# Rescheduling one gate product of the last batch into the closing group, with matching fill shares and a rewritten final output combination

A Trainium2 kernel in Tile, reviewed for correctness before it was run.

## The reference

~~~python
import numpy as np
import jax
import jax.numpy as jnp
def _softmax(x, axis=-1):
    return jax.nn.softmax(x, axis=axis)
def _gelu(x):
    return jax.nn.gelu(x, approximate=True)
def _silu(x):
    return jax.nn.silu(x)
def _sigmoid(x):
    return jax.nn.sigmoid(x)
def _layernorm(x, axis=-1, eps=1e-05):
    m = jnp.mean(x, axis=axis, keepdims=True)
    v = jnp.var(x, axis=axis, keepdims=True)
    return (x - m) / jnp.sqrt(v + eps)
def _scatter_add(tgt, idx, src, axis=0):
    return tgt.at[idx].add(src)
def _segment_sum(src, seg, n):
    return jax.ops.segment_sum(src, seg, n)
kernel_name = 'mk_recurrent_d1_jaxref_r2_9a3359'
def setup_inputs(seed: int=0):
    np.random.seed(seed)
    _w = jnp.asarray
    def _L0_attn_setup():
        import jax, jax.numpy as jnp
        import numpy as np
        D_MODEL = 512
        N_HEADS = 16
        D_K = D_MODEL // N_HEADS
        WINDOW = 256
        NEG_INF = -1e+30
        key = jax.random.key(seed)
        ks = jax.random.split(key, 9)
        d = D_MODEL
        scale = 0.02
        return {'x': jax.random.normal(ks[0], (1, 1024, d), dtype=jnp.float32), 'Wq': jax.random.normal(ks[1], (d, d), dtype=jnp.float32) * scale, 'bq': jax.random.normal(ks[2], (d,), dtype=jnp.float32) * scale, 'Wk': jax.random.normal(ks[3], (d, d), dtype=jnp.float32) * scale, 'bk': jax.random.normal(ks[4], (d,), dtype=jnp.float32) * scale, 'Wv': jax.random.normal(ks[5], (d, d), dtype=jnp.float32) * scale, 'bv': jax.random.normal(ks[6], (d,), dtype=jnp.float32) * scale, 'Wo': jax.random.normal(ks[7], (d, d), dtype=jnp.float32) * scale, 'bo': jax.random.normal(ks[8], (d,), dtype=jnp.float32) * scale}
    _L0_attn_in = _L0_attn_setup()
    def _L0_ffn_setup():
        import jax, jax.numpy as jnp
        import numpy as np
        MAX_VAL = 100.0
        key = jax.random.key(seed)
        k1, k2, k3 = jax.random.split(key, 3)
        B, S, D_IN, D_OUT = (4, 4096, 512, 512)
        x = jax.random.normal(k1, (B, S, D_IN), dtype=jnp.float32)
        weights = jax.random.normal(k2, (D_OUT, D_IN), dtype=jnp.float32)
        scale = jnp.ones((D_OUT,), dtype=jnp.float32)
        bias = jax.random.normal(k3, (D_OUT,), dtype=jnp.float32)
        return {'x': x, 'weights': weights, 'scale': scale, 'bias': bias}
    _L0_ffn_in = _L0_ffn_setup()
    _d = {'L0_attn_x': _L0_attn_in['x'], 'L0_attn_Wq': _L0_attn_in['Wq'], 'L0_attn_bq': _L0_attn_in['bq'], 'L0_attn_Wk': _L0_attn_in['Wk'], 'L0_attn_bk': _L0_attn_in['bk'], 'L0_attn_Wv': _L0_attn_in['Wv'], 'L0_attn_bv': _L0_attn_in['bv'], 'L0_attn_Wo': _L0_attn_in['Wo'], 'L0_attn_bo': _L0_attn_in['bo'], 'L0_ffn_weights': _L0_ffn_in['weights'], 'L0_ffn_scale': _L0_ffn_in['scale'], 'L0_ffn_bias': _L0_ffn_in['bias']}
    _x0 = _d['L0_attn_x']
    _d['L0_attn_x'] = jax.random.normal(jax.random.fold_in(jax.random.key(seed), 1), (8, 1024, 512), dtype=_x0.dtype)
    del _x0
    return _d
def reference(L0_attn_x, L0_attn_Wq, L0_attn_bq, L0_attn_Wk, L0_attn_bk, L0_attn_Wv, L0_attn_bv, L0_attn_Wo, L0_attn_bo, L0_ffn_weights, L0_ffn_scale, L0_ffn_bias):
    def _L0_attn_ref(x, Wq, bq, Wk, bk, Wv, bv, Wo, bo):
        import jax, jax.numpy as jnp
        import numpy as np
        D_MODEL = 512
        N_HEADS = 16
        D_K = D_MODEL // N_HEADS
        WINDOW = 256
        NEG_INF = -1e+30
        B, L, D = x.shape
        H, dk, W = (N_HEADS, D_K, WINDOW)
        def proj(Wm, bm):
            y = jnp.einsum('bld,ed->ble', x, Wm) + bm
            return y.reshape(B, L, H, dk).transpose(0, 2, 1, 3)
        q = proj(Wq, bq)
        k = proj(Wk, bk)
        v = proj(Wv, bv)
        scores = jnp.einsum('bhid,bhjd->bhij', q, k) / jnp.sqrt(jnp.asarray(dk, x.dtype))
        if W < L:
            im = jnp.arange(L) % W
            tile_mask = im[:, None] >= im[None, :]
            scores = jnp.where(tile_mask, scores, NEG_INF)
        probs = jax.nn.softmax(scores, axis=-1)
        attn = jnp.einsum('bhij,bhjd->bhid', probs, v)
        out = attn.transpose(0, 2, 1, 3).reshape(B, L, D)
        out = jnp.einsum('bld,ed->ble', out, Wo) + bo
        return out
    def _L0_ffn_ref(x, weights, scale, bias):
        import jax, jax.numpy as jnp
        import numpy as np
        MAX_VAL = 100.0
        w = (weights >= 0.0).astype(x.dtype) * 2.0 - 1.0
        y = jnp.einsum('bsi,oi->bso', x, w)
        y = y * scale + bias
        y = jnp.clip(y, -MAX_VAL, MAX_VAL)
        return y
    x = L0_attn_x
    xn = _layernorm(x, axis=-1)
    s = _L0_attn_ref(xn, L0_attn_Wq, L0_attn_bq, L0_attn_Wk, L0_attn_bk, L0_attn_Wv, L0_attn_bv, L0_attn_Wo, L0_attn_bo)
    g = _silu(_L0_ffn_ref(xn, L0_ffn_weights, L0_ffn_scale, L0_ffn_bias))
    x = x + s * g
    return x
_drawn_inputs = setup_inputs
def setup_inputs(seed=0):
    import zlib
    import numpy as np
    out = dict(_drawn_inputs(seed))
    spreads = {'L0_ffn_scale': (1.0, 0.2)}
    factors = {'L0_attn_bq': 22.212, 'L0_attn_bk': 64.0, 'L0_ffn_bias': 3.253}
    for name, (base, spread) in spreads.items():
        noise = np.random.default_rng([zlib.crc32(name.encode()), seed]).standard_normal(out[name].shape)
        drawn = base * np.exp(spread * noise) if base else spread * noise
        out[name] = jnp.asarray(drawn.astype(out[name].dtype))
    for name, factor in factors.items():
        out[name] = (out[name] * factor).astype(out[name].dtype)
    return out
~~~

## The kernel before

This version passed the check below.

Parts that the change does not touch are left out, as marked.

~~~python
import math
from contextlib import ExitStack
import concourse.bass as bass
import concourse.tile as tile
from concourse import mybir
from concourse.masks import make_identity
from concourse._compat import with_exitstack
F32 = mybir.dt.float32
F32R = mybir.dt.float32r
BF16 = mybir.dt.bfloat16
AF = mybir.ActivationFunctionType
ALU = mybir.AluOpType
AX = mybir.AxisListType
P = 128
B = 8
L = 1024
D = 512
H = 16
DK = D // H
WINDOW = 256
NT = L // P
NC = D // P
NH = P // DK
HALF = 512
EPS = 1e-5
MAX_VAL = 100.0
MASKED = -1e30
LOWEST = -3.0e38
SCALE = 1.0 / math.sqrt(DK)
NW = L // WINDOW
MT = P // NW
assert MT == 32 and DK == 32 and NW == 4
S_QUADS = [
# ... lines 34 to 43 left out
T_QUADS = [
# ... lines 45 to 54 left out
NQ = len(T_QUADS)
assert NQ == len(S_QUADS)
FIRST = {1: 0, 0: 6}
LAST = {1: 6, 0: 8}
TOTAL = {1: 0, 0: 7}
# ... lines 60 to 76 left out
):
    nc = tc.nc
    PSUM = bass.MemoryType.PSUM
    def pool(name, bufs, **kw):
        return ctx.enter_context(tc.tile_pool(name=name, bufs=bufs, **kw))
# ... lines 82 to 85 left out
    vpool = pool("vpool", 12)
    qk = pool("qk", 3)
    heads = pool("heads", 6)
    probs = pool("probs", 2)
# ... lines 90 to 101 left out
    def bank(name, dtype=F32, n=512):
        return ps_t.tile([P, n], dtype, tag="bank", name=name)
    def temp(name):
        return tmp.tile([P, D], F32, tag="tmp", name=name)
# ... lines 106 to 108 left out
    def load_x(b, it, queue=nc.sync):
        where, tag = (vpool, "v") if (b, it // 4) == (0, 1) else (xpool, "x")
        t = where.tile([P, D], F32, tag=tag, name=f"x_{b}_{it}")
# ... lines 112 to 119 left out
    def chunks(where, tag, name):
        t = where.tile([P, NC, D], F32, tag=tag, name=name)
# ... lines 122 to 129 left out
    bias_c = const.tile([P, 3 * NC], F32, name="bias_c")
# ... lines 131 to 137 left out
    for name, src in (("fscale", fscale), ("fbias", fbias), ("bo", bo)):
        t = const.tile([P, D], F32, name=f"{name}_r")
        nc.sync.dma_start(t, src.partition_broadcast(P))
        rows[name] = t
    fetch_weight(
        "wo", wo,
        [heads.tile([P, 1, D], F32, tag="a0", name=f"wo_st_{o}") for o in range(NC)], [nc.sync],
    )
    ident = const.tile([P, P], F32, name="ident")
    make_identity(nc, ident)
    identb = const.tile([P, P], BF16, name="identb")
    neg_half = const.tile([P, 4], F32, name="neg_half")
    nc.gpsimd.memset(neg_half, -0.5)
    ones = const.tile([P, DK], F32, name="ones")
    nc.gpsimd.memset(ones, 1.0)
    neg1 = const.tile([P, P], BF16, name="neg1")
    nc.gpsimd.memset(neg1, -1.0)
    after = const.tile([P, P], BF16, name="after")
    place_of = const.tile([P, P], BF16, name="place_of")
# ... lines 157 to 165 left out
    def more_constants():
        nc.vector.tensor_copy(identb, ident)
        for h in range(NH):
            own = slice(h * MT, (h + 1) * MT)
            nc.vector.tensor_copy(
                stage[own, :].rearrange("r (m w) -> r m w", w=NW),
                ident[own, own].unsqueeze(2).to_broadcast([MT, MT, NW]),
            )
        nc.vector.tensor_copy(place_of, stage)
    class Work:
        def __init__(
# ... lines 177 to 186 left out
    def evacuate(dst, src):
        copies[0] += 1
        if copies[0] % 2:
            nc.vector.tensor_copy(dst, src)
        else:
            nc.scalar.copy(dst, src)
    def turn_weight(name):
        def turn(c):
            if c == 0:
                wT[name] = const.tile(
# ... lines 197 to 199 left out
            if name == "wk":
                if c == 0:
                    staged["quad"] = ps_q.tile([P, NH, 512], F32, tag="quad", name="wkT")
# ... lines 203 to 209 left out
            if name == "fw":
                sg = temp(f"sign_{c}")
                nc.vector.tensor_scalar(sg, ps, 0.0, 2.0, ALU.is_ge, ALU.mult)
                nc.vector.tensor_scalar(dst[:, c, :], sg, -1.0, None, ALU.add)
            elif name == "wo":
                nc.scalar.mul(dst[:, c, :], ps, 0.5)
                turned.add(("wo", c))
            elif name == "wk":
                staged["copy", c] = lambda: (
                    nc.vector.tensor_copy(dst[:, c, :], ps) if c % 2
                    else nc.scalar.copy(dst[:, c, :], ps)
                )
# ... lines 222 to 225 left out
    def norm_work(b, half):
        its = range(4 * half, 4 * half + 4)
        mv, rstd, shift_by = {}, {}, {}
        def stats(i, it):
            if i == 0:
                mv[0] = small.tile([P, 4, 2], F32, tag="mv", name=f"mv_{b}_{half}")
            st = small.tile([P, 6], F32, tag="st", name=f"st_{b}_{it}")
            nc.vector.bn_stats(st, xt[b, it])
            nc.vector.bn_aggr(mv[0][:, i, :], st)
        def scale(lo=0, hi=4):
            if lo == 0:
                rstd[0] = small.tile([P, 4], F32, tag="rstd", name=f"rstd_{b}_{half}")
            r = rstd[0][:, lo:hi]
            nc.gpsimd.tensor_scalar(r, mv[0][:, lo:hi, 1], EPS, None, ALU.add)
            nc.gpsimd.tensor_tensor(r, r, neg_half[:, lo:hi], ALU.pow)
            if b == 0:
                return
            shift_by[0] = small.tile([P, 4], F32, tag="nmr", name=f"nmr_{b}_{half}")
            scaled.add((b, half))
            nc.gpsimd.tensor_tensor(shift_by[0], mv[0][:, :, 0], rstd[0], ALU.mult)
            nc.gpsimd.tensor_scalar(shift_by[0], shift_by[0], -1.0, None, ALU.mult)
        def normalise(i, it):
            x = xt[b, it]
            normed.add((b, it))
            if b == 0:
                nc.vector.tensor_scalar(
                    x, x, mv[0][:, i, 0:1], rstd[0][:, i : i + 1], ALU.subtract, ALU.mult
                )
                return
# ... lines 255 to 257 left out
        def turn(i, it):
            if (b, half) not in xnT:
                xnT[b, half] = seq.tile([P, NC, HALF], F32, tag="xnT", name=f"xnT_{b}_{half}")
            turned.add((b, it))
            ps = bank(f"xnT_ps_{b}_{it}")
            x = xt.pop((b, it))
# ... lines 264 to 304 left out
    def values_work(b, it):
        def after(ps):
            vt[b, it] = vpool.tile([P, D], F32, tag="v", name=f"v_{b}_{it}")
# ... lines 308 to 315 left out
    def heads_work(b, g, half, which):
        w, bias, into = {"q": ("wq", bq_c, qt), "k": ("wk", bk_c, kt)}[which]
        def after(ps):
            if (b, g) not in into:
                into[b, g] = qk.tile([P, L], F32, tag=which, name=f"{which}_{b}_{g}")
# ... lines 321 to 334 left out
    def gate_work(b, it, plain=False):
        part, y, t = {}, {}, {}
        def split():
            src = xn_cols(b, it)
            for i in range(2):
                part[i] = parts.tile([P, NC, P], F32R, tag=f"x{i}", name=f"x{i}_{b}_{it}", bufs=2)
            nc.scalar.copy(part[0], src)
            nc.gpsimd.tensor_tensor(part[1], src, part[0].bitcast(F32), ALU.subtract)
        def after(ps):
            y[0] = temp(f"y_{b}_{it}")
            nc.vector.tensor_tensor(ps, ps, rows["fscale"], ALU.mult)
            nc.vector.tensor_tensor(y[0], ps, rows["fbias"], ALU.add)
            nc.gpsimd.tensor_scalar(y[0], y[0], MAX_VAL, -MAX_VAL, ALU.min, ALU.max)
        def squash():
            t[0] = temp(f"t_{b}_{it}")
            nc.scalar.activation(t[0], y[0], AF.Tanh, scale=0.5)
        def finish():
            nc.vector.scalar_tensor_tensor(t[0], t[0], 1.0, y[0], ALU.add, ALU.mult)
            if b not in gd:
                gd[b] = spill.tile([NT, P, D], F32, tag="g", name=f"g_{b}")
# ... lines 355 to 371 left out
        if plain:
            main = product(
                f"y_ps_{b}_{it}",
                [(lambda c=c: (xn_cols(b, it)[:, c, :], wT["fw"].bitcast(F32)[:, c, :]))
# ... lines 376 to 379 left out
            )
            return None, main, squash, finish
        halves = [
            Work(1.0, lambda: passes(0), edge=True, ready=lambda: bool(part), opens=True),
            Work(1.0, lambda: passes(1), ready=lambda: bool(hold), closes=True, slow=True),
        ]
        main = Work(
            2.0, both, lambda _: halves, edge=True, ready=lambda: bool(part),
            opens=True, closes=True, slow=True,
        )
        split = Work(0, split, ready=lambda: (b, it) in turned)
        return split, [main], squash, finish
    mt = const.tile([P, NT, P], BF16, name="mt")
    nc.gpsimd.memset(mt, 0.0)
    pm = const.tile([P, 2, NT, NH], F32, name="pm")
    nc.gpsimd.memset(pm, LOWEST)
    shift = {}
    def quad(name):
        return ps_q.tile([P, NH, 512], F32, tag="quad", name=name)
    def maxima_quad(b, g, n):
# ... lines 400 to 418 left out
        for i, lo, hi in S_QUADS[n]:
            w = hi - lo
            for h in range(NH):
                nc.tensor.matmul(
                    sc[:, h, at : at + w],
                    lhsT=qt[b, g][head_rows(h), i * P : (i + 1) * P],
                    rhs=kt[b, g][head_rows(h), lo:hi],
                    start=(at == 0 and not masked),
                    stop=True,
                    skip_group_check=True,
# ... lines 429 to 431 left out
        for i, lo, hi in S_QUADS[n]:
            w = hi - lo
            nc.vector.tensor_reduce(
                pm[:, 0 if lo == 0 else 1, i, :], sc[:, :, at : at + w], AX.X, ALU.max
            )
            at += w
    def shift_parts(half):
        its = slice(half * 4, half * 4 + 4)
        m = small.tile([P, 4, NH, 4], F32, tag="m", name="m", bufs=2)
        part = mt.rearrange("p i (h r) -> p i h r", h=NH)[:, its]
        both = pm.rearrange("p c i h -> p i h c")[:, its]
        def reduce(out, of, op=ALU.add, **kw):
            with nc.allow_low_precision(reason="parts of a maximum, together exact"):
                nc.vector.tensor_reduce(out, of, AX.X, op, **kw)
        reduce(m[:, :, :, 0], both, ALU.max)
        reduce(part[:, :, :, 0], both, ALU.max)
# ... lines 448 to 452 left out
    def shift_rows(b, g, half):
# ... lines 454 to 461 left out
        t = rows_p.tile([P, HALF], BF16, tag=f"shift{half}", name=f"shift_{b}_{g}_{half}")
# ... lines 463 to 471 left out
    def probs_quad(b, g, n):
# ... lines 473 to 508 left out
        if into:
            pt = total.tile([P, NH, HALF], F32, tag=f"total{into[0]}", name=f"p_{b}_{g}_{n}")
        else:
            pt = probs.tile([P, NH, HALF], F32, tag="p", name=f"p_{b}_{g}_{n}")
# ... lines 513 to 516 left out
    def attend_quad(b, g, n):
        segs, _ = segments(n)
        for k, (f, j, lo, w, at) in enumerate(segs):
            first = n == FIRST[f]
            if first:
                av[b, g, f] = ps_a.tile([P, HALF], F32, tag="av", name=f"av_{b}_{g}_{f}")
            for h in range(NH):
                nc.tensor.matmul(
                    av[b, g, f][head_rows(h), lo : lo + w],
                    lhsT=vt[b, j][:, g * P + h * DK : g * P + (h + 1) * DK],
                    rhs=pts[b, g, n][:, h, at : at + w],
                    start=first,
                    stop=(n == LAST[f] and all(s[0] != f for s in segs[k + 1 :])),
                    skip_group_check=True,
                )
    def add_probs(b, g, n, held=False):
        def add(f, m, lo, w, at):
            t, p = pts[b, g, TOTAL[f]], pts[b, g, m]
            n_at_once = max(HALF // w, 1)
            for h in range(0, NH, n_at_once):
                hs = slice(h, h + n_at_once)
                nc.gpsimd.tensor_tensor(
                    t[:, hs, lo : lo + w], t[:, hs, lo : lo + w], p[:, hs, at : at + w], ALU.add
                )
        for f, j, lo, w, at in segments(n)[0]:
            if n > TOTAL[f] and not held:
                add(f, n, lo, w, at)
        for f in (0, 1):
            if n == TOTAL[f] and held:
                for early in range(FIRST[f], n):
                    for f2, j, lo, w, at in segments(early)[0]:
                        if f2 == f:
                            add(f, early, lo, w, at)
    def keep_sum(b, g, f, ps):
        aT[b, g, f] = heads.tile([P, HALF], F32, tag=f"a{f}", name=f"aT_{b}_{g}_{f}")
        nc.scalar.copy(aT[b, g, f], ps)
    def sum_keys(b, g, f):
        ps = bank(f"sum_{b}_{g}_{f}")
        for h in range(NH):
            nc.tensor.matmul(
                ps[head_rows(h), :],
                lhsT=ones,
                rhs=pts[b, g, TOTAL[f]][:, h, :],
                start=True,
                stop=True,
                skip_group_check=True,
            )
        keep_sum(b, g, f, ps)
    sums = {}
    def sum_quad(b, g, n):
        segs, _ = segments(n)
        for k, (f, j, lo, w, at) in enumerate(segs):
            first = n == FIRST[f]
            last = n == LAST[f] and all(s[0] != f for s in segs[k + 1 :])
            if first:
                sums[f] = bank(f"sum_{b}_{g}_{f}")
            for h in range(NH):
                nc.tensor.matmul(
                    sums[f][head_rows(h), lo : lo + w],
                    lhsT=ones,
                    rhs=pts[b, g, n][:, h, at : at + w],
                    start=first,
                    stop=last,
                    skip_group_check=True,
                )
            if last:
                keep_sum(b, g, f, sums[f])
    def invert(b, g, f, part):
        r = aT[b, g, f][:, part * P : (part + 1) * P]
        nc.vector.reciprocal(r, r)
    def normalise_heads(b, g, f, part=None):
        cols = slice(0, HALF) if part is None else slice(part * P, (part + 1) * P)
        nc.vector.tensor_tensor(
            aT[b, g, f][:, cols], av[b, g, f][:, cols], aT[b, g, f][:, cols], ALU.mult
        )
    back = {}
    def output_work(b, it):
        def fetch():
            g = xres.tile([P, D], F32, tag="io", name=f"gb_{b}_{it}")
            nc.sync.dma_start(g, gd[b][it])
            where, tag = (xres, "io") if b + 1 < B else (xpool, "x")
            xr = where.tile([P, D], F32, tag=tag, name=f"xb_{b}_{it}")
            nc.sync.dma_start(xr, tokens(x, b, it))
            back[it] = g, xr
        def after(ps):
            gb, xr = back.pop(it)
            s = temp(f"s_{b}_{it}")
            nc.vector.tensor_tensor(ps, ps, rows["bo"], ALU.add)
            nc.vector.tensor_tensor(s, ps, gb, ALU.mult)
            nc.gpsimd.tensor_tensor(s, s, xr, ALU.add)
            nc.sync.dma_start(tokens(out, b, it), s)
        pairs = [
            (lambda g=g: (aT[b, g, it // 4][:, (it % 4) * P : (it % 4 + 1) * P], wT["wo"][:, g, :]))
            for g in range(NC)
        ]
        return fetch, product(f"o_ps_{b}_{it}", pairs, 0.86, after, lambda: it in back, True)
    def last_output(b, it):
        gb, xr = back.pop(it)
        s = temp(f"s_{b}_{it}")
        def ahead():
            nc.gpsimd.tensor_tensor(s, gb, rows["bo"], ALU.mult)
            nc.gpsimd.tensor_tensor(xr, xr, s, ALU.add)
        def rest():
            for part, queue in enumerate((nc.sync, nc.scalar)):
                at = slice(part * 256, part * 256 + 256)
                ps = bank(f"o_ps_{b}_{it}_{part}")
                for g in range(NC):
                    for h in range(NH):
                        cols = slice((it % 4) * P + h * DK, (it % 4) * P + (h + 1) * DK)
                        nc.tensor.matmul(
                            ps[head_rows(h), 0:256],
                            lhsT=aT[b, g, it // 4][:, cols],
                            rhs=wT["wo"][:, g, at],
                            start=(g == 0),
                            stop=(g == NC - 1),
                            skip_group_check=True,
                        )
                nc.vector.tensor_tensor(s[:, at], ps[:, 0:256], gb[:, at], ALU.mult)
                nc.vector.tensor_tensor(s[:, at], s[:, at], xr[:, at], ALU.add)
                queue.dma_start(tokens(out, b, it)[:, :, at], s[:, at])
        return ahead, rest
    def row_work():
        wide = []
        def spread():
            wide.append(temp("bvb").rearrange("p (c t) -> p c t", c=NC))
            nc.vector.tensor_copy(wide[0], bv_c.unsqueeze(2).to_broadcast([P, NC, P]))
        def after(ps):
            nc.vector.scalar_tensor_tensor(rows["bo"], rows["bo"], 0.5, ps, ALU.mult, ALU.add)
        return spread, product(
            "bo_ps", [(lambda c=c: (wide[0][:, c, :], wT["wo"][:, c, :])) for c in range(NC)], 0.86, after,
            lambda: bool(wide) and all(("wo", c) in turned for c in range(NC)), True,
        )
    STEADY = (
        "V4 G2 V5 q20 | V7 G3 V6 k20 q21 G4 k21",
        "O4 G5 O5 | q30 N0 k30 O6 q31 G6 k31 G7",
        "N1 O7 O0 | O1 k00' V0' q00' O2 O3 q01'",
        "k01' V1' | q11' G0' V2' k10' G1' V3' k11' q10'",
    )
    OPENING = (
        "V2 G0 V3 V4 G1 V5 V7 V6 G2 k20 q21 k21",
        "G3 q20 q30 N0 k30 | G4 q31 G5 k31 G6 V0'",
        "G7 N1 W0 V1' W1 | k00' W2 q00' W3 V2' V3' q01'",
        "k01' G0' | q11' k10' R G1' k11' q10'",
    )
    CLOSING = (
        "V4 V5 | q20 V7 V6 k20 q21 k21",
        "O4 O5 | q30 k30 O6 q31 O7 k31",
        "H2 O0 H3 O1 H4 O2 H5 O3 H6 H7 |",
        "-",
    )
    class Block:
        def __init__(self, at, main):
            self.at, self.main, self.head, self.tail = at, main, [], []
            self.early = False
        def work(self):
            def free(fns):
                return [fn if isinstance(fn, Work) else Work(0, fn) for fn in fns]
            works = free(self.head) + self.main + free(self.tail)
            for w in works:
                w.early = self.early
            return works
    blocks, links = [], []
    def link(i, fn, tail=False):
        links.append((i, fn, tail))
    def plan(b, g, text):
        for word in text.split():
            kind, number = word[0], word.strip("'")[1:]
            bb = b + word.count("'")
            i = len(blocks)
            if kind == "|":
                for block in blocks:
                    block.early = block.early or block.at == (b, g)
                continue
            if kind == "N":
                half = int(number)
                stats, scale, normalise, turn = norm_work(b + 1, half)
                for k in range(4):
                    done = lambda key=(b + 1, 4 * half + k): key in normed
                    there = lambda key=(b + 1, 4 * half + k): key in xt
                    link(
                        i - 5 + (2 + k // 2 if half else 0) + k // 2,
                        Work(0, stats[k], late=True, ready=there),
                    )
                    by = lambda key=(b + 1, half): key in scaled
                    link(i + half + max(1, k), Work(0, normalise[k], ready=by))
                    link(i + half + 2 + k, Work(0.5, turn[k], turn=True, ready=done))
                link(i - 2 + 2 * half, Work(0, scale, late=True, ready=there))
                continue
            if kind == "-":
                main = []
            elif kind in "qk":
                main = heads_work(bb, int(number[0]), int(number[1]), kind)
            elif kind == "V":
                main = values_work(bb, int(number))
            elif kind == "W":
                main = [Work(0.5, turn_weight("wo")[int(number)], turn=True)]
            elif kind == "R":
                spread, main = row_work()
                link(i - 3, spread)
            elif kind == "O":
                fetch, main = output_work(b - 1, int(number))
                link(i - 1, fetch)
            else:
                split, main, squash, finish = gate_work(bb, int(number), kind == "H")
                if split is not None:
                    link(i - 3, split)
                later = 1 if b in (0, B - 1) else 0
                link(i + 2 + later, squash)
                link(i + 3 + later, finish)
            blocks.append(Block((b, g), main))
    for b in range(B):
        for g in range(NC):
            n0 = len(blocks)
            plan(b, g, (OPENING if b == 0 else STEADY if b + 1 < B else CLOSING)[g])
            if b + 1 == B:
                continue
            if g == 0:
                for it in range(4):
                    link(n0 + 1 + it, lambda b=b, it=it: load_x(b + 1, it))
            elif g == 1:
                for k in range(4):
                    ready = lambda key=(b + 1, k - 1): key[1] < 0 or key in turned
                    fn = lambda b=b, it=4 + k: load_x(b + 1, it)
                    link(n0 + 5 + k, Work(0, fn, ready=ready), True)
    for i, fn, tail in links:
        block = blocks[min(max(i, 0), len(blocks) - 1)]
        if isinstance(fn, Work) and fn.cost:
            block.main.insert(len(block.main) - 1, fn)
        elif tail or i >= len(blocks):
            block.tail.append(fn)
        else:
            block.head.append(fn)
    def beside(b, g):
        return [work for block in blocks if block.at == (b, g) for work in block.work()]
    class Beside:
        def __init__(self, work, own):
            self.work = list(work)
            self.own = list(own)
        def share(self):
            even = (sum(w.cost for w in self.work) + sum(self.own)) / len(self.own)
            return even - self.own.pop(0)
        def closes_slowly(self, want):
            for w in self.work:
                want -= w.cost
                if w.slow or want < 0:
                    return w.slow and want > -0.1
            return False
        def turn_ahead(self):
            i = next((i for i, w in enumerate(self.work) if w.turn), None)
            if i is None or not self.work[i].ready():
                return 0
            cost = 0.0
            for w in self.work:
                cost += 0 if w.turn else w.cost
                if cost > 2.4:
                    return 0
                if w.cost and not w.ready():
                    w = self.work.pop(i)
                    w.run()
                    return w.cost
            return 0
        def fill(self, want, kept=None, early=False, turns=1):
            spent, edge, put_off = 0.0, [], []
            since, slow, next_open = 9.0, False, False
            while self.work:
                w = self.work[0]
                if early and not w.early:
                    break
                free = w.cost == 0
                if not (free or w.turn or w.ready()):
                    while edge:
                        edge.pop(0).run()
                if not w.ready() or w.turn and turns < 1:
                    if not (free or w.turn):
                        break
                    turns = 0 if w.turn else turns
                    put_off.append(self.work.pop(0))
                    continue
                if w.late:
                    behind.append(w)
                elif free and kept is not None:
                    kept.append(w)
                elif free or spent + w.cost <= want + 0.1:
                    if w.edge:
                        edge.append(w)
                    else:
                        w.run()
                elif spent > want - (0.3 if w.cost == 1 else 0.1):
                    break
                elif w.split:
                    self.work[0:1] = w.split(want - spent)
                    for part in self.work[:2]:
                        part.early = w.early
                    continue
                elif w.edge:
                    edge.append(w)
                else:
                    w.run()
                if w.opens:
                    next_open = since < 9
                since += w.cost
                if w.closes:
                    since, slow, next_open = 0.0, w.slow, False
                turns -= w.turn
                spent += w.cost
                self.work.pop(0)
            again = []
            for w in edge:
                if w.turn and next_open and (slow or since < 0.8):
                    again.append(w)
                else:
                    w.run()
            self.work[0:0] = again + put_off
            if again:
                spent -= sum(w.cost for w in again)
                spent += self.fill(want - spent, kept, early, 0)
            return spent
    behind = []
    sides = {}
    def side(b, g):
        if (b, g) not in sides:
            old = (b, g) != (0, 0)
            own = [0.35, 0, 0.86 * old, 0, 0, 0, 0, 0.35, 0.86]
            sides[b, g] = Beside(beside(b, g), own)
        return sides[b, g]
    norms = [norm_work(0, half) for half in range(2)]
    warm = ps_a.tile([P, 512], F32, tag="av", name="warm")
    def idle_turns(n):
        for _ in range(n):
            nc.tensor.transpose(warm[:, 0:P], ident, ident)
    idle_turns(36)
    stats, scale, normalise, turn = norms[0]
    key_turns, first_keys = turn_weight("wk"), heads_work(0, 0, 0, "k")
    first_keys = [w.split(0.43) for w in first_keys]
    stats[0]()
    stats[1]()
    scale(0, 2)
    for k in range(2):
        normalise[k]()
    for k in range(2):
        turn[k]()
    idle_turns(4)
    for c in range(NC):
        key_turns[c]()
    staged["copy", 0]()
    stats[2]()
    staged["copy", 2]()
    staged["copy", 1]()
    staged["copy", 3]()
    stats[3]()
    scale(2, 4)
    for k in range(2, 4):
        normalise[k]()
    for low, _ in first_keys:
        low.run()
    ps = ps_a.tile([P, 512], F32, tag="av", name="bias_ps")
    nc.tensor.transpose(ps[:, 0 : 3 * NC], bias_r, ident[0 : 3 * NC, 0 : 3 * NC])
    nc.scalar.copy(bias_c, ps[:, 0 : 3 * NC])
    idle_turns(6)
    for k in range(2, 4):
        turn[k]()
        idle_turns(4)
    for _, high in first_keys:
        high.run()
    more_constants()
    stats, scale = norms[1][:2]
    for k in range(0, 4, 2):
        stats[k]()
        stats[k + 1]()
        scale(k, k + 2)
    for fn in turn_weight("wq"):
        fn()
    for w in heads_work(0, 0, 0, "q"):
        w.run()
    for k in range(4):
        norms[1][2][k]()
        norms[1][3][k]()
    for w in heads_work(0, 0, 1, "q"):
        w.run()
    def woven(works, turns):
        turns = [Work(0.5, fn) for fn in turns]
        return works[:2] + turns[:1] + works[2:] + turns[1:]
    wv_turns, fw_turns = turn_weight("wv"), turn_weight("fw")
    start = heads_work(0, 0, 1, "k")
    start += woven(heads_work(0, 1, 1, "q"), wv_turns[:2])
    start += woven(heads_work(0, 1, 0, "k"), wv_turns[2:])
    start += values_work(0, 0)
    start += woven(heads_work(0, 1, 1, "k"), fw_turns[:2])
    start += woven(heads_work(0, 1, 0, "q"), fw_turns[2:])
    start += values_work(0, 1)
    start = Beside(start, [0] * NQ)
    for n in range(NQ):
        maxima_quad(0, 0, n)
        if n == 6:
            shift_parts(1)
        if n == NQ - 1:
            shift_parts(0)
        start.fill(start.share())
        if n == 7:
            shift_rows(0, 0, 1)
    start.fill(1e9)
    steps = [(b, g, n) for b in range(B) for g in range(NC) for n in range(NQ)]
    for s, (b, g, n) in enumerate(steps):
        last = (b, g) == (B - 1, NC - 1)
        nxt = None if last else (b, g + 1) if g + 1 < NC else (b + 1, 0)
        old = None if (b, g) == (0, 0) else (b, g - 1) if g else (b - 1, NC - 1)
        turn = {0: (b, g, 0), 7: (*nxt, 1) if nxt else None}.get(n)
        add = {LAST[1] + 2: None if last else (b, g, 1), 2: (*old, 0) if old else None}.get(n)
        now, kept = side(b, g), []
        mine = now.own[0]
        share = now.share()
        line = [now, side(*nxt)] if nxt else [now]
        def fill(want, kept=None, turns=1):
            spent = 0.0
            for one in line:
                if spent < want - 0.1:
                    spent += one.fill(want - spent, kept, one is not now, turns)
                if any(w.cost and not w.turn for w in one.work):
                    break
            return spent
        probs_quad(b, g, n)
        if s:
            attend_quad(*steps[s - 1])
            if last and n:
                sum_quad(*steps[s - 1])
            else:
                add_probs(*steps[s - 1], held=True)
        if add:
            sum_keys(*add)
            invert(*add, 0)
        if n == 0 and old is not None:
            invert(*old, 1, 2)
            invert(*old, 1, 3)
        first = nxt is not None and turn and now.closes_slowly(1.2 - mine)
        if first:
            shift_rows(*turn)
        want = max(1.2 + 0.86 * (s == 0) - mine, 0.0) if nxt else share
        spent = fill(want, kept, 0)
        if nxt and spent < want - 0.5:
            spent += fill(want - spent, kept)
        share -= spent
        if turn and not first:
            shift_rows(*turn)
        if nxt is not None:
            maxima_quad(*nxt, n)
            if n == 6:
                shift_parts(1)
            if n == 8:
                shift_parts(0)
        if not last:
            add_probs(b, g, n)
        if add:
            invert(*add, 1)
        if old is not None:
            if n == 0:
                normalise_heads(*old, 1)
            if n == 3:
                invert(*old, 0, 2)
                invert(*old, 0, 3)
            if n == 4:
                normalise_heads(*old, 0)
        if last and n == LAST[1] + 1:
            for part in range(4):
                invert(b, g, 1, part)
            normalise_heads(b, g, 1)
        for w in kept:
            w.run()
        spent = now.fill(1e9) if n == NQ - 1 else 0.0
        if nxt:
            want = max(share, 2.45 if len(S_QUADS[n]) > 1 else 2.35) - spent
            turned_now = now.turn_ahead()
            want -= turned_now
            want -= fill(want, turns=0 if turned_now else 1)
            if want > 0.5:
                want -= fill(want, turns=2)
        if n == NQ - 1:
            if nxt:
                for w in now.work:
                    w.early = True
                side(*nxt).work[0:0] = now.work
            continue
        for w in behind[:2]:
            w.run()
        del behind[:2]
    b, g = B - 1, NC - 1
    attend_quad(b, g, NQ - 1)
    sum_quad(b, g, NQ - 1)
    units = {it: output_work(b, it) for it in range(NT)}
    order = (4, 5, 6, 7, 0, 1, 2, 3)
    for it in order[:2]:
        units[it][0]()
    for i, it in enumerate(order):
        if i + 2 < NT:
            units[order[i + 2]][0]()
        if i + 1 < NT and order[i + 1] < 4:
            invert(b, g, 0, order[i + 1])
            normalise_heads(b, g, 0, order[i + 1])
        if it == order[-1]:
            rest()
            continue
        if it == order[-2]:
            ahead, rest = last_output(b, order[-1])
            ahead()
        for w in units[it][1]:
            w.run()
_INS = [
    "L0_attn_x",
    "L0_attn_Wq",
    "L0_attn_bq",
    "L0_attn_Wk",
    "L0_attn_bk",
    "L0_attn_Wv",
    "L0_attn_bv",
    "L0_attn_Wo",
    "L0_attn_bo",
    "L0_ffn_weights",
    "L0_ffn_scale",
    "L0_ffn_bias",
]
_OUTS = [((B, L, D), "float32")]
def kernel(**inputs):
    import numpy as _np
    import concourse.bacc as _bacc
    import concourse.tile as _tile
    from concourse import mybir as _mybir
    from concourse.bass_utils import run_bass_kernel_spmd as _run
    nc = _bacc.Bacc("TRN2", target_bir_lowering=False, num_devices=1)
    arrays, args = {}, []
    for name in _INS:
        a = _np.ascontiguousarray(inputs[name])
        arrays[f"in_{name}_dram"] = a
        args.append(
            nc.dram_tensor(
                f"in_{name}_dram", a.shape, _mybir.dt.from_np(a.dtype), kind="ExternalInput"
            ).ap()
        )
    for i, (shape, dtype) in enumerate(_OUTS):
        dt = _mybir.dt.from_np(_np.dtype(dtype))
        args.append(nc.dram_tensor(f"out_{i}_dram", shape, dt, kind="ExternalOutput").ap())
    with _tile.TileContext(nc) as tc:
        tile_gated_window_attention(tc, *args)
    r = _run(nc, [arrays], core_ids=[0])
    got = tuple(r.results[0][f"out_{i}_dram"] for i in range(len(_OUTS)))
    return got[0]
~~~

## The change

The last head group of the last batch had no projection work to put beside its attention, so the tensor engine waited there. The change takes the gate of token tile 1 out of the previous batch's closing plan and runs it as the plain product `H1` in that last group, two pieces at the first step and half a piece at each later one. Every batch now has its own entry in `PLANS`. The last output tile multiplies by the gate in place in PSUM and then adds the residual into SBUF.

~~~diff
--- before.py
+++ after.py
@@ -630,10 +630,10 @@
                             start=(g == 0),
                             stop=(g == NC - 1),
                             skip_group_check=True,
                         )
-                nc.vector.tensor_tensor(s[:, at], ps[:, 0:256], gb[:, at], ALU.mult)
-                nc.vector.tensor_tensor(s[:, at], s[:, at], xr[:, at], ALU.add)
+                nc.vector.tensor_tensor(ps[:, 0:256], ps[:, 0:256], gb[:, at], ALU.mult)
+                nc.vector.tensor_tensor(s[:, at], ps[:, 0:256], xr[:, at], ALU.add)
                 queue.dma_start(tokens(out, b, it)[:, :, at], s[:, at])
         return ahead, rest
     def row_work():
         wide = []
@@ -657,13 +657,14 @@
         "G3 q20 q30 N0 k30 | G4 q31 G5 k31 G6 V0'",
         "G7 N1 W0 V1' W1 | k00' W2 q00' W3 V2' V3' q01'",
         "k01' G0' | q11' k10' R G1' k11' q10'",
     )
+    BEFORE_LAST = STEADY[:3] + ("k01' V1' | q11' G0' V2' k10' V3' k11' q10'",)
     CLOSING = (
         "V4 V5 | q20 V7 V6 k20 q21 k21",
         "O4 O5 | q30 k30 O6 q31 O7 k31",
-        "H2 O0 H3 O1 H4 O2 H5 O3 H6 H7 |",
-        "-",
+        "H2 O0 H3 O1 H4 O2 H5 O3 H6 H7",
+        "H1",
     )
     class Block:
         def __init__(self, at, main):
             self.at, self.main, self.head, self.tail = at, main, [], []
@@ -701,11 +702,9 @@
                     link(i + half + max(1, k), Work(0, normalise[k], ready=by))
                     link(i + half + 2 + k, Work(0.5, turn[k], turn=True, ready=done))
                 link(i - 2 + 2 * half, Work(0, scale, late=True, ready=there))
                 continue
-            if kind == "-":
-                main = []
-            elif kind in "qk":
+            if kind in "qk":
                 main = heads_work(bb, int(number[0]), int(number[1]), kind)
             elif kind == "V":
                 main = values_work(bb, int(number))
             elif kind == "W":
@@ -723,12 +722,13 @@
                 later = 1 if b in (0, B - 1) else 0
                 link(i + 2 + later, squash)
                 link(i + 3 + later, finish)
             blocks.append(Block((b, g), main))
+    PLANS = [OPENING] + [STEADY] * (B - 3) + [BEFORE_LAST, CLOSING]
     for b in range(B):
         for g in range(NC):
             n0 = len(blocks)
-            plan(b, g, (OPENING if b == 0 else STEADY if b + 1 < B else CLOSING)[g])
+            plan(b, g, PLANS[b][g])
             if b + 1 == B:
                 continue
             if g == 0:
                 for it in range(4):
@@ -949,8 +949,10 @@
             invert(*old, 1, 3)
         first = nxt is not None and turn and now.closes_slowly(1.2 - mine)
         if first:
             shift_rows(*turn)
+        if not nxt:
+            share = 1.72 if n == 0 else 0.43
         want = max(1.2 + 0.86 * (s == 0) - mine, 0.0) if nxt else share
         spent = fill(want, kept, 0)
         if nxt and spent < want - 0.5:
             spent += fill(want - spent, kept)
~~~

## The check

The check is the build for the chip, then a run in the instruction-level simulator with its race detector on. The run must end, and the outputs must be finite and agree with the reference within bounds. The ways it can end:

A. it passes
B. a data race: two accesses to the same memory (SBUF, PSUM or DRAM) that nothing orders, a PSUM bank conflict among them
C. a semaphore race: a wait that different increments can meet, or an increment or clear that is not ordered with a wait and can change what the wait sees
D. deadlock or hang: instructions wait on each other for ever, whether the build finds the cycle, the simulator stops, or the run times out
E. NaN or inf turns up in an output or on the way
F. wrong values: finite, but they differ from the reference by more than the check allows
G. a read of memory that was never written or still holds another tile's data, or an access out of bounds
H. the build refuses the kernel: no space, an operand or instruction that the hardware rules do not allow, or a check of the builder such as low-precision accumulation
I. the chip stops the program with an error

## The review, before the run

**Plan tables.** `[OPENING] + [STEADY] * (B - 3) + [BEFORE_LAST, CLOSING]` has 1 + 5 + 1 + 1 = 8 entries, so `PLANS[b][g]` stays in range. `BEFORE_LAST` drops only `G1'`, and `H1` replaces it, so gate tile 1 of batch 7 is still made exactly once. No remaining text contains `-`, so removing that branch is safe. Dropping `|` from `CLOSING[2]` only keeps that group's blocks from running during (7,1).

**Draining.** `H1` has four pieces; the visible 0.86 costs suggest 3.44 in all. The share 1.72 at n=0 takes two whole pieces, and 0.43 at later steps takes halves, so it ends near n=4. If the pieces do not split, it ends sooner. `now.fill(1e9)` at n=8 drains anything left. `now.share()` still pops `own` once per step.

**DRAM spill.** `H1`'s finish writes `gd[7][1]`. Its reader, `units[1][0]()`, is traced in the closing loop after every step, and the spill is a pool tile, so the dependency is tracked.

**Operands.** `xnT[7,0]` is among the last `xnT` tiles, and `wT["fw"]` is constant. Both are still live in (7,3).

**`heads` slots.** The seventh `a1` tile, `aT[7,2,1]`, needs O4–O7 of batch 6, done in (7,1). The seventh `a0` tile, written at n=2 of (7,3), needs O0–O3, done by the end of (7,2).

**PSUM banks.** A quad takes four banks. At least two `av` banks are needed, so `bank` probably has two slots. `y_ps_7_1` is open from n=0 to about n=4, and `sums[1]` from n=1 to n=7. `sum_keys(7,2,0)` at n=2 then needs a third bank and waits. It can wait safely: the remaining `H1` matmuls read only `xnT` and `fw`, so they can be scheduled ahead and release `y_ps`. Nothing they need depends on that sum, so there is delay but no cycle.

**Accumulation.** Each `bank` tile has its own bank. Only the later pieces of `H1`, which do not start the group, should be split at 0.43, so no second start should clear written-bits.

**Last output.** `ps[:, 0:256] = ps * gb` is an fp32 VectorE write into PSUM with one PSUM input, which the Trainium skill's PSUM page allows. The second instruction also has one PSUM input. `s` was last read by `ahead()`'s add into `xr`; Tile orders the overwrite. The arithmetic is unchanged.

**Least trusted: the `tmp` slots.** Squash and finish of H6, H7 and H1 all have link indices at or past `len(blocks)`, so they go to the tail of the last block. That block was empty; now `H1`'s main precedes its tail. First writes under tag `tmp` therefore run y6, t5, y7, y1, t6, t7, t1.

When t6 is written, y6, y7 and y1 are all live, because each is released only after its own finish. That needs four slots. With three, t6 would wait for y6, y6 for finish 6, and finish 6 for t6: a slot deadlock at build.

The old order already came to four tiles (y5, y6, t5 and y7), since finish 5 stands behind H7. So the passing version suggests that at least four exist.

The size of `tmp` is not shown. An SBUF estimate: constants about 50 KiB; `vpool`, `qk`, `heads` and `probs` 88; totals 16; `xnT` 16; `parts` 8; shift rows and small tiles about 3; five `x` tiles 10; three `io` tiles 6. That is about 197 of roughly 208 KiB and leaves about five tiles of 2 KiB. Four suffice: finish 6 does not wait for t7 and frees two slots. The usual load of two y, one t and one s also suggests at least four.

**Numerics.** `H1` uses the same plain fp32 path as H2–H7, so accuracy is not reduced.

Chances: A 61, B 2, C 1, D 27, E 1, F 3, G 2, H 2, I 1.

Forecast: A.

## The result

The version deadlocked.

~~~text
DeadlockException: Deadlock detected!
Tile sum_7_2_0_21655 (needed by I-21656, InstMatmult from kernel.py::556) is waiting for a slot of tag 'bank' of pool 'ps_t' (bufs=2); all of that tag's slots are held by sum_7_3_1_21627, y_ps_7_1_21580.
If the tiles on a line above must be live at the same time, raise bufs= for their tag or give some of them another tag.
  line 1058, in kernel: with _tile.TileContext(nc) as tc:
~~~

## The repair

A later version passed the same check. Against the failing version:

~~~diff
--- before.py
+++ after.py
@@ -656,20 +656,20 @@
         "V2 G0 V3 V4 G1 V5 V7 V6 G2 k20 q21 k21",
         "G3 q20 q30 N0 k30 | G4 q31 G5 k31 G6 V0'",
         "G7 N1 W0 V1' W1 | k00' W2 q00' W3 V2' V3' q01'",
         "k01' G0' | q11' k10' R G1' k11' q10'",
     )
     BEFORE_LAST = STEADY[:3] + ("k01' V1' | q11' G0' V2' k10' V3' k11' q10'",)
     CLOSING = (
         "V4 V5 | q20 V7 V6 k20 q21 k21",
         "O4 O5 | q30 k30 O6 q31 O7 k31",
-        "H2 O0 H3 O1 H4 O2 H5 O3 H6 H7",
-        "H1",
+        "H2 H1 O0 H3 O1 H4 O2 H5 O3 H6 H7 |",
+        "-",
     )
     class Block:
         def __init__(self, at, main):
             self.at, self.main, self.head, self.tail = at, main, [], []
             self.early = False
         def work(self):
             def free(fns):
                 return [fn if isinstance(fn, Work) else Work(0, fn) for fn in fns]
             works = free(self.head) + self.main + free(self.tail)
@@ -697,19 +697,21 @@
                     link(
                         i - 5 + (2 + k // 2 if half else 0) + k // 2,
                         Work(0, stats[k], late=True, ready=there),
                     )
                     by = lambda key=(b + 1, half): key in scaled
                     link(i + half + max(1, k), Work(0, normalise[k], ready=by))
                     link(i + half + 2 + k, Work(0.5, turn[k], turn=True, ready=done))
                 link(i - 2 + 2 * half, Work(0, scale, late=True, ready=there))
                 continue
-            if kind in "qk":
+            if kind == "-":
+                main = []
+            elif kind in "qk":
                 main = heads_work(bb, int(number[0]), int(number[1]), kind)
             elif kind == "V":
                 main = values_work(bb, int(number))
             elif kind == "W":
                 main = [Work(0.5, turn_weight("wo")[int(number)], turn=True)]
             elif kind == "R":
                 spread, main = row_work()
                 link(i - 3, spread)
             elif kind == "O":
@@ -944,20 +946,18 @@
         if add:
             sum_keys(*add)
             invert(*add, 0)
         if n == 0 and old is not None:
             invert(*old, 1, 2)
             invert(*old, 1, 3)
         first = nxt is not None and turn and now.closes_slowly(1.2 - mine)
         if first:
             shift_rows(*turn)
-        if not nxt:
-            share = 1.72 if n == 0 else 0.43
         want = max(1.2 + 0.86 * (s == 0) - mine, 0.0) if nxt else share
         spent = fill(want, kept, 0)
         if nxt and spent < want - 0.5:
             spent += fill(want - spent, kept)
         share -= spent
         if turn and not first:
             shift_rows(*turn)
         if nxt is not None:
             maxima_quad(*nxt, n)
~~~

## Which parts matter

Each of these was run through the same check:

- only the part of the repair at lines 665 to 666 (from `"H2 O0 H3 O1 H4 O2 H5 O3 H6 H7",`) of the failing version: was refused by the build ("ValueError: invalid literal for int() with base 10: '' /   line 1059, in kernel: tile_gated_window_attention(tc, *args) /   line 730, in tile_gated_window_attention: plan(b, g, PLANS[b][g])")
- only the part of the repair at lines 706 to 706 (from `if kind in "qk":`) of the failing version: deadlocked, as before
- only the part of the repair at lines 953 to 954 (from `if not nxt:`) of the failing version: deadlocked, as before
- the repair without its part at lines 665 to 666 (from `"H2 O0 H3 O1 H4 O2 H5 O3 H6 H7",`) of the failing version: deadlocked, as before
- the repair without its part at lines 706 to 706 (from `if kind in "qk":`) of the failing version: was refused by the build ("ValueError: invalid literal for int() with base 10: '' /   line 1057, in kernel: tile_gated_window_attention(tc, *args) /   line 730, in tile_gated_window_attention: plan(b, g, PLANS[b][g])")
- the repair without its part at lines 953 to 954 (from `if not nxt:`) of the failing version: passed the check

## Why

**The fault.** The failing version puts the gate product `H1` in the last head group of the last batch, `(7, 3)`. Its accumulator `y_ps_7_1` is a tile of tag `bank` in pool `ps_t`, and the message gives that tag two slots. In this group a third such tile is wanted before either of the first two is closed in code order.

**Order in the code, steps n of (7, 3).**

1. n = 0: `spent = fill(want, kept, 0)` runs the first pieces of `H1` and opens `y_ps_7_1`. The failing version sets `share = 1.72 if n == 0 else 0.43`. If a piece costs 0.86, as the neighbouring products do, two of four pieces run here; the cost of the plain product is not printed. The first holder is thus open.
2. n = 1: `if last and n:` sends the step to `sum_quad`. Quad 0 is `FIRST[1]`, so `sums[f] = bank(...)` opens `sum_7_3_1`, the second holder. It is copied out only after quad `LAST[1]` = 6, which `sum_quad` handles at n = 7.
3. n = 2: `add` is `(*old, 0)`, that is (7, 2, 0), so `sum_keys(*add)` wants `sum_7_2_0`. This is the waiter. The call stands above the `fill` of the same step.
4. Later: the rest of `H1`, with the VectorE reads that release `y_ps_7_1`, and at n = 7 the close of `sum_7_3_1`.

The tile numbers agree with this order: 21580, 21627, 21655. The waiter needs one holder to be released, and both releases lie behind it in code order. The builder found no way to run them first. Elsewhere a sum made by `sum_keys` holds its bank for four matmuls and one copy. Only in the last group does `sum_quad` keep a bank from n = 1 to n = 7, so only there do a split product and a `sum_keys` make three.

**The repair.** The lines at 665 to 666 move `H1` into the third group, between `H2` and `O0`, and leave the last group with `"-"`. At n = 2 of (7, 3) the open tiles are then `sum_7_3_1` and `sum_7_2_0`, two for two slots. This cures the fault, because the third live tile is gone.

The line at 706 restores the `"-"` branch. Without it the new plan text falls through to `int(number)` with an empty string, which is the ValueError of two of the runs. It is needed for the text to parse and does not remove the deadlock: alone it deadlocked as before.

The lines at 953 to 954 do not matter to the check. Removing them alone deadlocked, and the repair with them left in passed. With 706 restored and 953 to 954 removed but `H1` still in the last group, it also deadlocked, so the place of `H1` is the cause and not those share values. `BEFORE_LAST`, `PLANS` and the rewritten last output stay in the passing version and are innocent.

**Not settled.** No shown dependence makes the rest of `H1` need `sum_7_2_0`; it reads `xnT` and the gate weights. Why those matmuls were not run ahead is not shown. The result fits a tensor stream kept in code order at this point, whether by the scheduler or by lines left out. A `tmp` shortage behind `y_7_1` is not named in the message. The restored `|` was not run apart from the move of `H1`. Closing `H1` before n = 2 inside the last group might also work; not run.

## On a chip

The build stops with the DeadlockException, so no program for the chip comes out of it and nothing can go wrong there. This rests on the tool message alone; nothing shown says how a hand-synchronised program with the same order would behave.

## The review in hindsight

The review found the exact place and the three tiles: "`sum_keys(7,2,0)` at n=2 then needs a third bank and waits." It even guessed the two slots. It then closed the suspicion with "It can wait safely: the remaining `H1` matmuls read only `xnT` and `fw`, so they can be scheduled ahead and release `y_ps`."

That step took leave to reorder for a promise to reorder. Having no data dependence on the waiter was treated as enough for the release to come first. No printed line shows that the tensor work traced after `sum_keys` would be issued before it.

The test to apply was code order. `sum_keys(*add)` stands above `fill` in the step, the review's own count puts the end of `H1` near n=4, and `sums[1]` stays open to n=7. Both releases therefore follow the third first write, with demand three against two slots.

Least trust went to `tmp`, which the message does not name. The cause was named in effect, but D got 27 and the forecast was A.

## What to carry to other kernels

When work is moved into another phase of a schedule, count the live tiles of each shared tag in that phase, at every first write, in code order. An accumulator held open over many steps takes a slot for all of them, so with two slots a product split over the same steps leaves nothing for a short use between. If every holder's release comes after the waiter in code order and needs work behind the waiter on an engine kept in code order, expect a slot deadlock, and do not rely on the scheduler to run the release early there even where no data dependence forbids it.
